# A change to a kernel

A Trainium2 kernel in Tile for eight cores. Each change is traced through the code before it is run; then its result is given, and at the end why.

## The inputs

From the reference program:

~~~python
kernel_name = 'mk_adaln_d1_jaxref_r8_0bcd7a'
~~~

The reference program's inputs, by name, type and shape, before any split over the cores:

~~~text
L0_attn_x: bfloat16 [2, 1024, 256]
L0_attn_W_qkvz: bfloat16 [12288, 256]
L0_attn_W_ba: bfloat16 [64, 256]
L0_attn_conv_w: bfloat16 [8192, 4]
L0_attn_dt_bias: bfloat16 [32]
L0_attn_A_log: bfloat16 [32]
L0_attn_norm_w: bfloat16 [128]
L0_attn_W_out: bfloat16 [256, 4096]
L0_ffn_gate_weight: bfloat16 [8, 256]
L0_ffn_gate_up_weights: bfloat16 [8, 352, 256]
L0_ffn_down_weights: bfloat16 [8, 256, 176]
L0_ffn_shared_gate_up: bfloat16 [704, 256]
L0_ffn_shared_down: bfloat16 [256, 352]
L0_c: bfloat16 [2, 256]
L0_wmod: bfloat16 [256, 1536]
~~~

## The kernel

This version passes the check below. Parts that the changes do not touch are left out, as marked.

~~~python
import math
import numpy as np
import ml_dtypes
import concourse.bass as bass
import concourse.tile as tile
from concourse import mybir
from concourse.kernels.custom_comms.mesh import (
    tile_mesh_allgather_device,
    tile_mesh_reducescatter_device,
)
F32 = mybir.dt.float32
BF = mybir.dt.bfloat16
U8 = mybir.dt.uint8
AF = mybir.ActivationFunctionType
OP = mybir.AluOpType
AX = mybir.AxisListType
ALL = ("core_a", "core_b", "hbm")
GROUPS = [list(range(8))]
def input_shard_spec():
    return {
        "L0_attn_W_qkvz": (ALL, None),
        "L0_attn_W_ba": (ALL, None),
        "L0_attn_dt_bias": (ALL,),
        "L0_attn_A_log": (ALL,),
        "L0_attn_W_out": (None, ALL),
    }
LEVELS = (2, 4, 8, 16, 32)
class PeClock:
    def __init__(self, eng):
        self.eng = eng
        self.t = 0.0
    def _add(self, k, m, n):
        c = max(n * 0.00052, 0.03)
        if k <= 64:
            c *= 0.5
        if m <= 64:
            c *= 0.5
        self.t += max(c, 0.009)
    def matmul(self, out, lhsT, rhs, **kw):
        n = 1
        for v in rhs.shape[1:]:
            n *= v
        self._add(lhsT.shape[0], lhsT.shape[1], n)
        return self.eng.matmul(out, lhsT, rhs, **kw)
    def transpose(self, out, in_, ident):
        self._add(in_.shape[0], in_.shape[1], in_.shape[0])
        return self.eng.transpose(out, in_, ident)
def _const_tables():
    p = np.arange(128)
    half = p // 64
    q = p % 64
    same = half[:, None] == half[None, :]
    ident = np.eye(128)
    ubd = same & (q[:, None] <= q[None, :])
    lbd = same & (q[:, None] > q[None, :])
    h0 = np.repeat((half == 0)[:, None], 128, 1)
    h1 = np.repeat((half == 1)[:, None], 128, 1)
    i = np.arange(64)
    neg = np.where(i[None, :] < q[:, None], -30000.0, 0.0)
    tri = (q[:, None] <= i[None, :])
    i64 = (q[:, None] == i[None, :])
    big = np.concatenate([ident, ubd, lbd, h0, h1, neg, tri, i64], axis=1).astype(ml_dtypes.bfloat16)
    masks = []
    for b in (1,) + LEVELS:
        blk = (q[:, None] // (2 * b) == i[None, :] // (2 * b))
        m = blk & ((q[:, None] // b) % 2 == 0) & ((i[None, :] // b) % 2 == 1)
        masks.append(m)
    m = np.stack(masks, axis=1).astype(np.uint8)
    flat = np.arange(1408) // 176
    sel = (flat[None, :] == np.arange(8)[:, None]).astype(ml_dtypes.bfloat16)
    return big, m.reshape(128, -1), sel
def kernel(tc: tile.TileContext, ins: dict, outs: list) -> None:
    nc = tc.nc
    V, A, G, T, SY = nc.vector, nc.scalar, nc.gpsimd, PeClock(nc.tensor), nc.sync
    x = ins["L0_attn_x"].rearrange("b s d -> (b s) d")
    wqkvz = ins["L0_attn_W_qkvz"]
    out = outs[0]
    big_np, mask_np, sel_np = _const_tables()
    big_d = nc.inline_tensor(big_np, name="cbig")
    mask_d = nc.inline_tensor(mask_np, name="cmask")
    sel_d = nc.inline_tensor(sel_np, name="csel")
    import contextlib
    es = contextlib.ExitStack()
    with es:
        cst = es.enter_context(tc.sbuf_pool(name="cst", bufs=1))
        gen = es.enter_context(tc.psum_pool(name="gen", bufs=2))
        tps = es.enter_context(tc.psum_pool(name="tps", bufs=1))
        rps = es.enter_context(tc.psum_pool(name="rps", bufs=1))
        gtp = es.enter_context(tc.sbuf_pool(name="gtp", bufs=1))
        sp = es.enter_context(tc.sbuf_pool(name="sp", bufs=2))
        kqp = es.enter_context(tc.sbuf_pool(name="kqp", bufs=3))
        stp = es.enter_context(tc.sbuf_pool(name="stp", bufs=2))
        tp1 = es.enter_context(tc.sbuf_pool(name="tp1", bufs=1))
        eap = contextlib.ExitStack()
        ap_ = eap.enter_context(tc.sbuf_pool(name="ap", bufs=1))
        esu = contextlib.ExitStack()
        su = esu.enter_context(tc.sbuf_pool(name="su", bufs=1))
        def gps(shape, dtype=F32):
            return gen.tile(shape, dtype, tag="p", name="p")
        def tb_(i, shape, dtype=F32):
            return tps.tile(shape, dtype, tag=f"t{i}", name=f"t{i}")
        trot = [0]
        def gpt(shape, dtype=F32):
            trot[0] = (trot[0] + 1) % 3
            return tb_(trot[0], shape, dtype)
        pid = SY.partition_id()
        A.preload_act_table_set("natural_log_exp_and_others")
        big = cst.tile([128, 832], BF, name="big")
        SY.dma_start(out=big[:, 0:128], in_=big_d[:, 0:128])
        ident = big[:, 0:128]
        ubd = big[:, 128:256]
        lbd = big[:, 256:384]
        h01 = [big[:, 384:512], big[:, 512:640]]
        negm = big[:, 640:704]
        tri = big[:, 704:768]
        i64 = big[:, 768:832]
        xin = su.tile([128, 16, 256], BF, name="xin")
        wq = su.tile([128, 12, 256], BF, name="wq")
        wmod = su.tile([128, 2, 1536], BF, name="wmod")
        def ld_x(s):
            for b in range(2):
                i = b * 8 + 2 * s
                SY.dma_start(out=xin[:, i:i + 2, :], in_=x[i * 128:(i + 2) * 128, :].rearrange("(t p) d -> p t d", p=128))
        def ld_mod(j):
            A.dma_start(out=wmod[:, :, j * 512:(j + 1) * 512], in_=ins["L0_wmod"][:, j * 512:(j + 1) * 512].rearrange("(k p) o -> p k o", p=128))
        csb = cst.tile([2, 256], BF, name="csb")
        G.dma_start(out=csb[:], in_=ins["L0_c"][:, :])
        ld_x(0)
        ld_mod(0)
        for k in range(2):
            A.dma_start(out=wq[:, 6 * k:6 * k + 6, :], in_=wqkvz[k * 768:(k + 1) * 768, :].rearrange("(t p) d -> p t d", p=128))
        SY.dma_start(out=big[:, 128:832], in_=big_d[:, 128:832])
        cw = cst.tile([128, 2, 4, 4], BF, name="cw")
        cwd = ins["L0_attn_conv_w"]
        SY.dma_start(out=cw[:, :, 0, :], in_=cwd[bass.ds(pid * 256, 256), :].rearrange("(k p) t -> p k t", p=128))
        SY.dma_start(out=cw[:, :, 1, :], in_=cwd[bass.ds(pid * 256 + 2048, 256), :].rearrange("(k p) t -> p k t", p=128))
        for k in range(2):
            SY.dma_start(out=cw[:, k, 2:4, :], in_=cwd[bass.ds(pid * 512 + 4096 + k * 256, 256), :].rearrange("(r p) t -> p r t", p=128))
        masks = cst.tile([128, 6, 64], U8, name="masks")
        G.dma_start(out=masks[:], in_=mask_d[:].rearrange("p (l i) -> p l i", l=6))
        wba = cst.tile([8, 256], BF, name="wba")
        G.dma_start(out=wba[:], in_=ins["L0_attn_W_ba"][:, :])
        dtb = cst.tile([128, 4], BF, name="dtb")
        alog = cst.tile([128, 4], BF, name="alog")
        G.dma_start(out=dtb[:], in_=ins["L0_attn_dt_bias"][:].partition_broadcast(128))
        G.dma_start(out=alog[:], in_=ins["L0_attn_A_log"][:].partition_broadcast(128))
        normw = cst.tile([128, 1], BF, name="normw")
        G.dma_start(out=normw[:], in_=ins["L0_attn_norm_w"][:].unsqueeze(1))
        wo = cst.tile([128, 2, 512], BF, name="wo")
        G.dma_start(out=wo[:], in_=ins["L0_attn_W_out"][:, :].rearrange("(k p) f -> p k f", p=128))
        for s in range(1, 4):
            ld_x(s)
        for j in (1, 2):
            ld_mod(j)
        ET = mybir.EngineType
        eman = contextlib.ExitStack()
        eman.enter_context(tc.manual_schedule(engines={ET.PE, ET.Activation, ET.DVE, ET.Pool}))
        eps5 = cst.tile([128, 1], F32, name="eps5")
        V.memset(eps5[:], 1e-5)
        epsk = cst.tile([128, 1], F32, name="epsk")
        V.memset(epsk[:], 1.28e-4)
        zero1 = cst.tile([128, 1], F32, name="zero1")
        V.memset(zero1[:], 0.0)
        one1 = cst.tile([128, 1], F32, name="one1")
        V.memset(one1[:], 1.0)
        half = cst.tile([128, 1], F32, name="half")
        V.memset(half[:], 0.5)
        mhalf = cst.tile([128, 1], F32, name="mhalf")
        V.memset(mhalf[:], -0.5)
        ones32 = cst.tile([128, 128], F32, name="ones32")
        V.memset(ones32[:], 1.0)
        ebase = cst.tile([128, 1], F32, name="ebase")
        V.memset(ebase[:], math.e)
        onesb = cst.tile([128, 1], BF, name="onesb")
        V.memset(onesb[:], 1.0)
        onesm = cst.tile([128, 128], F32, name="onesm")
        V.memset(onesm[:], 1.0 / 256.0)
        T1b = [cst.tile([128, 8, 2, 128], BF, name=f"T1b{i}") for i in range(2)]
        ATb = [cst.tile([128, 8, 2, 128], BF, name=f"ATb{i}") for i in range(2)]
        c32 = cst.tile([128, 2, 2], F32, name="c32")
        scf = cst.tile([128, 2, 2], F32, name="scf")
        sc = cst.tile([128, 2, 3, 2], BF, name="sc")
        def SC1():
            cps0 = gpt([128, 2, 2], BF)
            for kt in range(2):
                T.transpose(cps0[:, kt], csb[:, kt * 128:(kt + 1) * 128], big[0:2, 0:2])
            V.tensor_copy(c32[:], cps0[:])
            A.activation(scf[:], c32[:], AF.Exp, scale=-1.0)
        def SC2():
            V.tensor_scalar(scf[:], scf[:], 1.0, None, OP.add)
            V.reciprocal(scf[:], scf[:])
            V.tensor_tensor(out=scf[:], in0=scf[:], in1=c32[:], op=OP.mult)
            for j in range(3):
                V.tensor_copy(sc[:, :, j, :], scf[:])
                if j < 2:
                    V.tensor_tensor(out=scf[:], in0=scf[:], in1=sc[:, :, j, :], op=OP.subtract)
        mod = cst.tile([128, 6, 2, 2], F32, name="mod")
        modv = mod[:].rearrange("p a k b -> p (a k) b")
        def MODgen(j3):
            mps = gps([128, 4, 3, 2])
            for j in range(4):
                for kt in range(2):
                    T.matmul(mps[:, j].rearrange("p a b -> p (a b)"), wmod[:, kt, j3 * 512 + j * 128:j3 * 512 + (j + 1) * 128], sc[:, kt].rearrange("p a b -> p (a b)"), start=(kt == 0), stop=(kt == 1))
            mv3 = modv[:, j3 * 4:(j3 + 1) * 4]
            V.tensor_copy(mv3, mps[:, :, 2, :])
            V.tensor_tensor(out=mv3, in0=mv3, in1=mps[:, :, 1, :], op=OP.add)
            V.tensor_tensor(out=mv3, in0=mv3, in1=mps[:, :, 0, :], op=OP.add)
            for j in (1, 4):
                if j // 2 == j3:
                    V.tensor_scalar(mod[:, j], mod[:, j], 1.0, None, OP.add)
            for j in (2, 5):
                if j // 2 != j3:
                    continue
                mneg = cst.tile([128, 2, 2], F32, name=f"mneg{j}")
                V.tensor_scalar(mneg[:], mod[:, j], -1.0, None, OP.mult)
                V.tensor_tensor(out=mneg[:], in0=mneg[:], in1=mod[:, j], op=OP.max)
                V.tensor_scalar(mneg[:], mneg[:], 0.25, None, OP.max)
                msgn = cst.tile([128, 2, 2], F32, name=f"msgn{j}")
                V.tensor_scalar(msgn[:], mod[:, j], 0.0, 2.0, OP.is_ge, OP.mult)
                V.tensor_scalar(msgn[:], msgn[:], -1.0, None, OP.add)
                V.tensor_tensor(out=mod[:, j], in0=mneg[:], in1=msgn[:], op=OP.mult)
            yield
        WT = ap_.tile([128, 2, 1536], BF, name="WT")
        def WTR(g):
            for kt in range(2):
                ps = gps([128, 768], BF)
                for t in range(6):
                    T.transpose(ps[:, t * 128:(t + 1) * 128], wq[:, g * 6 + t, kt * 128:(kt + 1) * 128], ident)
                A.copy(WT[:, kt, g * 768:(g + 1) * 768], ps[:])
        diag = ap_.tile([128, 8, 4, 128], BF, name="diag")
        cw32 = cst.tile([128, 8, 4], F32, name="cw32")
        nexpA = cst.tile([128, 4], F32, name="nexpA")
        dtb32 = cst.tile([128, 4], F32, name="dtb32")
        WbaT = cst.tile([128, 2, 8], BF, name="WbaT")
        def SMALL():
            V.tensor_copy(cw32[:], cw[:].rearrange("p k c t -> p (k c) t"))
            V.tensor_copy(dtb32[:], dtb[:])
            A.activation(nexpA[:], alog[:], AF.Exp)
            V.tensor_scalar(nexpA[:], nexpA[:], -1.0, None, OP.mult)
            ps = gpt([128, 2, 8], BF)
            for kt in range(2):
                T.transpose(ps[:, kt, :], wba[:, kt * 128:(kt + 1) * 128], big[0:8, 0:8])
            V.tensor_copy(WbaT[:], ps[:])
        st6 = cst.tile([128, 16, 6], F32, name="st6")
        mv = cst.tile([128, 4, 4, 2], F32, name="mv")
        rstd = cst.tile([128, 4, 4], F32, name="rstd")
        hT = ap_.tile([128, 2, 16, 2, 64], BF, name="hT")
        xnp = esu.enter_context(tc.sbuf_pool(name="xnp", bufs=2))
        def STATS(s, js):
            for j in js:
                i = (j // 2) * 8 + 2 * s + j % 2
                V.bn_stats(st6[:, i, :], xin[:, i, :])
                V.bn_aggr(mv[:, s, j, :], st6[:, i, :])
        def RSTD(s):
            V.tensor_scalar(rstd[:, s], mv[:, s, :, 1], 1e-5, None, OP.add)
            G.tensor_tensor(out=rstd[:, s], in0=rstd[:, s], in1=mhalf[:].broadcast_to([128, 4]), op=OP.pow)
        def LNgen(s):
            xn = xnp.tile([128, 4, 256], BF, name="xn")
            for b in range(2):
                for k in range(2):
                    i = b * 8 + 2 * s + k
                    j = b * 2 + k
                    V.tensor_scalar(xn[:, j, :], xin[:, i, :], mv[:, s, j, 0:1], rstd[:, s, j:j + 1], OP.subtract, OP.mult)
            for kt in range(2):
                ps = gps([128, 2, 256], BF)
                for b in range(2):
                    for k in range(2):
                        T.transpose(ps[:, b, k * 128:(k + 1) * 128], xn[:, b * 2 + k, kt * 128:(kt + 1) * 128], ident)
                for b in range(2):
                    if b:
                        V.tensor_scalar(hT[:, kt, 4 * s:4 * s + 4, b, :], ps[:, b, :].rearrange("p (c t) -> p c t", c=4), mod[:, 1, kt, b:b + 1], mod[:, 0, kt, b:b + 1], OP.mult, OP.add)
                    else:
                        A.activation(hT[:, kt, 4 * s:4 * s + 4, b, :], ps[:, b, :].rearrange("p (c t) -> p c t", c=4), AF.Identity, bias=mod[:, 0, kt, b:b + 1], scale=mod[:, 1, kt, b:b + 1])
                yield
        beta = cst.tile([128, 32, 2], F32, name="beta")
        ghl = cst.tile([128, 2, 64], BF, name="ghl")
        ec = cst.tile([128, 4, 64], F32, name="ec")
        negeg = cst.tile([128, 64], F32, name="negeg")
        E = [cst.tile([128, 16, 64], BF, name=f"E{s}") for s in range(4)]
        def G1gen(s0, s1):
            n = 4 * (s1 - s0)
            us = slice(16 * s0, 16 * s1)
            bap = gps([128, n, 8])
            for c in range(n):
                for kt in range(2):
                    T.matmul(bap[:, c, :], hT[:, kt, 4 * s0 + c].rearrange("p b t -> p (b t)"), WbaT[:, kt, :], start=(kt == 0), stop=(kt == 1))
            ba = gtp.tile([128, n, 2, 2, 2], F32, name=f"ba{s0}")
            V.tensor_copy(ba[:].rearrange("p c k t r -> p c (k t r)"), bap[:])
            bq = ba[:, :, :, 0, :].rearrange("p c k r -> p (c k) r")
            bb = beta[:, 8 * s0:8 * s1, :]
            A.activation(bb, bq, AF.Exp, scale=-1.0)
            V.tensor_scalar(bb, bb, 1.0, None, OP.add)
            V.reciprocal(bb, bb)
            ax = gtp.tile([128, n, 4], F32, name=f"ax{s0}")
            V.tensor_tensor(out=ax[:].rearrange("p c (k r) -> p c k r", k=2), in0=ba[:, :, :, 1, :], in1=dtb32[:].rearrange("p (k r) -> p k r", k=2).unsqueeze(1).broadcast_to([128, n, 2, 2]), op=OP.add)
            an = gtp.tile([128, n, 4], F32, name=f"an{s0}")
            V.tensor_scalar(an[:], ax[:], -1.0, None, OP.mult)
            V.tensor_tensor(out=an[:], in0=an[:], in1=ax[:], op=OP.min)
            A.activation(an[:], an[:], AF.Exp)
            A.activation(an[:], an[:], AF.Ln, bias=one1[:])
            V.tensor_scalar(ax[:], ax[:], 0.0, None, OP.max)
            V.tensor_tensor(out=an[:], in0=an[:], in1=ax[:], op=OP.add)
            V.tensor_tensor(out=an[:], in0=an[:], in1=nexpA[:].unsqueeze(1).broadcast_to([128, n, 4]), op=OP.mult)
            gg = an[:].rearrange("p c f -> p (c f)")
            V.tensor_copy(ghl[:, 0, us], gg)
            V.tensor_tensor(out=ghl[:, 1, us], in0=gg, in1=ghl[:, 0, us], op=OP.subtract)
            yield
        def G2gen(s0, s1):
# ... lines 309 to 311 left out
            def mk_rh(s):
                rh = rhs[s] = gtp.tile([128, 16, 64], BF, name=f"rh{s % 2}")
                (V if s == 0 else G).tensor_tensor(out=rh[:], in0=tri.unsqueeze(1).broadcast_to([128, 16, 64]), in1=ghl[:, 0, 16 * s:16 * s + 16].unsqueeze(2).broadcast_to([128, 16, 64]), op=OP.mult)
# ... lines 315 to 332 left out
        nwn = cst.tile([128, 1], F32, name="nwn")
        WoT = cst.tile([128, 4, 256], BF, name="WoT")
        def DIAG(e, cs):
            for c in cs:
                for t in range(4):
                    e.tensor_scalar(diag[:, c, t, :], ident, cw32[:, c, t:t + 1], None, OP.mult)
        def WOgen():
            V.tensor_scalar(nwn[:], normw[:], -1.0, None, OP.mult)
            ps = gps([128, 4, 256], BF)
            for hd in range(4):
                for dt in range(2):
                    T.transpose(ps[:, hd, dt * 128:(dt + 1) * 128], wo[:, dt, hd * 128:(hd + 1) * 128], ident)
            V.tensor_scalar(WoT[:], ps[:], nwn[:], None, OP.mult)
            yield
        yT = cst.tile([128, 2, 4, 64], BF, name="yT")
        HALO = [cst.tile([128, 8, 2, 3], BF, name=f"halo{i}") for i in range(3)]
        XB, KQ, VT, ZS, KD, WTD, EPS2, PART = ({} for _ in range(8))
        XS = [None]
        done = {"W": set(), "C": set(), "T": set(), "D": set(), "CONV": set(), "V": set(), "Z": set()}
        def PROJgen(s):
            Xb = XB[s] = [tp1.tile([128, 2, 259], BF, name=f"Xb{c}") for c in range(8)]
# ... lines 354 to 366 left out
        def CONVgen(s):
            Xb = XB[s]
            kq = KQ[s] = [kqp.tile([128, 4, 2, 2, 64], BF, name=f"kq{k}") for k in range(2)]
            for k in range(2):
                for ty in (1, 0):
                    c = k * 4 + ty
                    ps = gps([128, 2, 256])
                    for t in range(4):
                        T.matmul(ps[:], diag[:, c, t, :], Xb[c][:, :, t:t + 256], start=(t == 0), stop=(t == 3))
                    A.activation(kq[k][:, :, 1 - ty], ps[:].rearrange("p b (c t) -> p c b t", c=4), AF.Silu)
                    if (k, ty) == (1, 0):
                        done["CONV"].add(s)
                    yield
        def Vgen(s):
            Xb = XB[s]
            while s >= 2 and s - 2 not in done["C"]:
                yield "wait"
            vt = VT[s] = sp.tile([128, 8, 2, 128], BF, name="vt")
            for c4 in range(4):
                ps = gps([128, 2, 2, 128])
                for k in range(2):
                    for r in range(2):
                        c = k * 4 + 2 + r
                        for t in range(4):
                            for b in range(2):
                                o0 = c4 * 64 + t
                                T.matmul(ps[b * 64:(b + 1) * 64, k, r, :], Xb[c][:, b, o0:o0 + 64], diag[:, c, t, :], start=(t == 0), stop=(t == 3))
                A.activation(vt[:, 2 * c4:2 * c4 + 2], ps[:], AF.Silu)
                yield
            done["V"].add(s)
        def Zgen(s):
            while s >= 2 and s - 2 not in done["D"]:
                yield "wait"
            zs = ZS[s] = sp.tile([128, 16, 128], BF, name="zs")
            for c4 in range(4):
                ps = gps([128, 2, 256])
                for k in range(2):
                    wcol = k * 768 + 512
                    for kt in range(2):
                        T.matmul(ps[:, k, :], hT[:, kt, 4 * s + c4].rearrange("p b t -> p (b t)"), WT[:, kt, wcol:wcol + 256], start=(kt == 0), stop=(kt == 1))
                A.activation(zs[:, 4 * c4:4 * c4 + 4].rearrange("p u d -> p (u d)"), ps[:].rearrange("p k f -> p (k f)"), AF.Silu)
                yield
            done["Z"].add(s)
        def second(ap, b):
            return ap.rearrange("p u (n t) -> p u n t", t=2 * b)[:, :, :, b:]
        def Tgen(s):
            kq = KQ[s]
            us = slice(16 * s, 16 * s + 16)
            sq = [tp1.tile([128, 4, 2, 2, 64], BF, name=f"sq{k}") for k in range(2)]
            for k in range(2):
                V.tensor_tensor(out=sq[k][:], in0=kq[k][:], in1=kq[k][:], op=OP.mult)
            X = tp1.tile([128, 8, 2, 64], BF, name="X")
# ... lines 419 to 427 left out
            KQs = tp1.tile([128, 8, 64], BF, name="KQs")
# ... lines 429 to 435 left out
            ss = tp1.tile([128, 8, 2], F32, name="ss")
            V.tensor_scalar(ss[:], ssp[:], 1.28e-4, None, OP.add)
            rk2 = tp1.tile([128, 8], F32, name="rk2")
            V.reciprocal(rk2[:], ss[:, :, 0])
            dinv = tp1.tile([128, 8], F32, name="dinv")
            G.tensor_tensor(out=dinv[:], in0=ss[:, :, 0], in1=half[:].broadcast_to([128, 8]), op=OP.pow)
            Xj = tp1.tile([128, 8, 2], F32, name="Xj")
            V.tensor_tensor(out=Xj[:], in0=beta[:, 8 * s:8 * s + 8, :], in1=rk2[:].unsqueeze(2).broadcast_to([128, 8, 2]), op=OP.mult)
            Xn = tp1.tile([128, 16], BF, name="Xn")
            V.tensor_scalar(Xn[:], Xj[:].rearrange("p q r -> p (q r)"), -1.0, None, OP.mult)
            E2 = tp1.tile([128, 8, 2, 64], BF, name="E2")
            V.tensor_tensor(out=E2[:].rearrange("p q r i -> p (q r) i"), in0=E[s][:], in1=Xn[:].unsqueeze(2).broadcast_to([128, 16, 64]), op=OP.mult)
            P = tp1.tile([128, 8, 2, 64], BF, name="P")
# ... lines 449 to 451 left out
            PT = tp1.tile([128, 8, 2, 64], BF, name="PT")
# ... lines 453 to 463 left out
            kT = sp.tile([128, 8, 128], BF, name="kT")
# ... lines 465 to 469 left out
            AT = ATb[s % 2]
            kd = KD[s] = sp.tile([128, 8, 2, 128], BF, name="kd")
            kdsc = tp1.tile([128, 8, 2], F32, name="kdsc")
            eps2 = EPS2[s] = sp.tile([128, 8], F32, name="eps2")
            for li, b2 in enumerate(LEVELS):
                nb = 64 // (2 * b2)
                XT = tp1.tile([128, 8, 2, 64], BF, name="XT")
                Vs = tp1.tile([128, 8, 2, 32], BF, name="Vs")
# ... lines 478 to 503 left out
                    V.tensor_scalar(eps2[:], ss[:, :, 1], 1.28e-4, None, OP.mult)
                elif li < 3:
                    b = li - 1
                    hb = slice(b * 64, (b + 1) * 64)
                    V.tensor_tensor(out=AT[hb, :, :, b * 64:(b + 1) * 64], in0=KQs[hb].unsqueeze(2).broadcast_to([64, 8, 2, 64]), in1=E2[hb], op=OP.mult)
                elif li == 3:
                    G.tensor_tensor(out=kd[:, :, 1, :], in0=kT[:], in1=kdsc[:, :, 1:2].broadcast_to([128, 8, 128]), op=OP.mult)
                    V.tensor_tensor(out=kd[:, :, 0, :], in0=kT[:], in1=kdsc[:, :, 0:1].broadcast_to([128, 8, 128]), op=OP.mult)
                yield
            T1 = T1b[s % 2]
            for b in range(2):
                hb = slice(b * 64, (b + 1) * 64)
                (V if b else G).tensor_tensor(out=T1[hb, :, :, b * 64:(b + 1) * 64], in0=X[hb], in1=dinv[hb].unsqueeze(2).unsqueeze(3).broadcast_to([64, 8, 2, 64]), op=OP.mult)
            XE = sp.tile([128, 8, 2, 64], BF, name="XE")
            V.tensor_tensor(out=XE[:].rearrange("p q r i -> p (q r) i"), in0=X[:].rearrange("p q r i -> p (q r) i"), in1=negeg[:, us].unsqueeze(2).broadcast_to([128, 16, 64]), op=OP.mult)
            done["T"].add(s)
            XS[0] = (Wgen(s, kT, XE), T.t + 2.5)
            yield 0.0
        def Wgen(s, kT, XE):
            Wt = WTD[s] = sp.tile([128, 8, 2, 2, 64], BF, name="Wt")
            for hf in range(2):
                wp_ = [gps([128, 4, 2, 64]) for b in range(2)]
                for qq in range(4):
                    q = 4 * hf + qq
                    for b in range(2):
                        hb = slice(b * 64, (b + 1) * 64)
                        T.matmul(wp_[b][:, qq].rearrange("p r i -> p (r i)"), kT[hb, q, :], XE[hb, q].rearrange("p r i -> p (r i)"), start=True, stop=True)
                A.copy(Wt[:, 4 * hf:4 * hf + 4, 0], wp_[0][:])
                V.tensor_copy(Wt[:, 4 * hf:4 * hf + 4, 1], wp_[1][:])
                yield 1.0
            done["W"].add(s)
        SST = [None]
        def Cgen(s):
            kq, vt, kd, Wt, T1, AT = KQ[s], VT[s], KD[s], WTD[s], T1b[s % 2], ATb[s % 2]
            PART[s] = sp.tile([128, 2, 4, 2, 64], BF, name="part")
            for c4 in range(4):
                first = s == 0 and c4 == 0
                S = SST[0]
                Sn = stp.tile([128, 2, 2, 2, 128], BF, name="S")
                u = 16 * s + 4 * c4
                uo = rps.tile([128, 2, 2, 128], F32, name="UO")
                for k in range(2):
                    q = c4 * 2 + k
                    for r in range(2):
                        T.matmul(uo[:, k, r, :], T1[:, q, r, :], vt[:, q, r, :], start=(k == 0 and r == 0), stop=(first and k == 1 and r == 1))
                if not first:
                    rp = rps.tile([128, 2, 2, 128], F32, name="R0")
                    for k in range(2):
                        for b in range(2):
                            T.matmul(rp[b * 64:(b + 1) * 64, k], kq[k][:, c4, 1, b, :], S[:, b, k], start=True, stop=True)
                    Rs = tp1.tile([128, 4, 128], BF, name="Rs")
                    V.tensor_tensor(out=Rs[:], in0=rp[:].rearrange("p k r d -> p (k r) d"), in1=negeg[:, u:u + 4].unsqueeze(2).broadcast_to([128, 4, 128]), op=OP.mult)
                    for k in range(2):
                        for r in range(2):
                            for b in range(2):
                                T.matmul(uo[b * 64:(b + 1) * 64, k, r, :], Wt[:, c4 * 2 + k, b, r, :], S[:, b, k, r, :], start=False, stop=(k == 1 and r == 1))
                Us = tp1.tile([128, 2, 2, 128], BF, name="Us")
                A.copy(Us[:], uo[:])
                SG = []
                if not first:
                    for b in range(2):
                        Sg = tp1.tile([128, 4, 128], BF, name=f"Sg{b}")
                        G.tensor_tensor(out=Sg[:], in0=S[:, b].rearrange("p k r d -> p (k r) d"), in1=ec[:, 2 + b, u:u + 4].unsqueeze(2).broadcast_to([128, 4, 128]), op=OP.mult)
                        SG.append(Sg)
                yield
                sb = [rps.tile([128, 2, 2, 128], F32, name=f"R{1 - b}") for b in range(2)]
                for k in range(2):
                    q = c4 * 2 + k
                    for r in range(2):
                        for b in range(2):
                            hb = slice(b * 64, (b + 1) * 64)
                            T.matmul(sb[b][:, k, r, :], kd[hb, q, r, :], Us[hb, k, r, :], start=True, stop=True)
                for b in range(2):
                    so = Sn[:, b].rearrange("p k r d -> p (k r) d")
                    si = sb[b][:].rearrange("p k r d -> p (k r) d")
                    if first:
                        V.tensor_copy(so, si)
                    else:
                        V.tensor_tensor(out=so, in0=si, in1=SG[b][:], op=OP.add)
                for k in range(2):
                    q = c4 * 2 + k
                    for r in range(2):
                        T.matmul(uo[:, k, r, :], AT[:, q, r, :], Us[:, k, r, :], start=True, stop=first)
                        if not first:
                            T.matmul(uo[:, k, r, :], ident, Rs[:, 2 * k + r, :], start=False, stop=True)
                O = stp.tile([128, 4, 128], BF, name="O", bufs=3)
                A.copy(O[:].rearrange("p (k r) d -> p k r d", k=2), uo[:])
                SST[0] = Sn
                if c4 == 3:
                    done["C"].add(s)
                Ds.append(Dgen(s, c4, O))
                yield
        Ds = []
        def Dgen(s, c4, O):
            while s not in done["Z"]:
                yield
            zs, eps2, part = ZS[s], EPS2[s], PART[s]
            sqj = stp.tile([128, 128], BF, name="sqj")
            ms = stp.tile([128, 2, 2], F32, name="ms")
            mf = ms[:].rearrange("p q r -> p (q r)")
            for j in range(4):
                A.activation(sqj[:], O[:, j, :], AF.Square, accum_out=mf[:, j:j + 1])
            yield
            V.scalar_tensor_tensor(ms[:], ms[:], 1.0 / 128.0, eps2[:, 2 * c4:2 * c4 + 2].unsqueeze(2).broadcast_to([128, 2, 2]), OP.mult, OP.add)
            G.tensor_tensor(out=mf, in0=mf, in1=mhalf[:].broadcast_to([128, 4]), op=OP.pow)
            yield
            yield
            og = stp.tile([128, 4, 128], BF, name="og")
            for j in range(4):
                V.scalar_tensor_tensor(og[:, j, :], O[:, j, :], mf[:, j:j + 1], zs[:, 4 * c4 + j, :], OP.mult, OP.mult)
            yield
            oT = stp.tile([128, 4, 128], BF, name="oT")
            ps = gps([128, 4, 128], BF)
            for hd in range(4):
                T.transpose(ps[:, hd, :], og[:, hd, :], ident)
            A.copy(oT[:], ps[:])
            yield
            ps = gps([128, 2, 2, 64])
            for dt in range(2):
                for hd in range(4):
                    T.matmul(ps[:, dt].rearrange("p b t -> p (b t)"), WoT[:, hd, dt * 128:(dt + 1) * 128], oT[:, hd, :], start=(hd == 0), stop=(hd == 3))
            V.tensor_tensor(out=part[:, :, c4], in0=ps[:], in1=mod[:, 2].unsqueeze(3).broadcast_to([128, 2, 2, 64]), op=OP.mult)
            if c4 == 3:
                tile_mesh_reducescatter_device(tc, yT[:, :, s, :], part[:].rearrange("p d c b t -> p d (c b t)"), "R p t (S c) -> S p t c", replica_groups=GROUPS, op=OP.add)
                done["D"].add(s)
            yield
        W = {}
        def Fgen():
            gu = ins["L0_ffn_gate_up_weights"]
            gw = pools["wp"].tile([8, 256], BF, name="gw")
            G.dma_start(out=gw[:], in_=ins["L0_ffn_gate_weight"][:, :])
            sel = pools["wp"].tile([8, 11, 128], BF, name="sel")
            G.dma_start(out=sel[:], in_=sel_d[:].rearrange("e (t p) -> e t p", t=11))
            xm = pools["wp"].tile([128, 2, 256], BF, name="xm")
            xr = x.rearrange("(m t) d -> t m d", t=64)
            for s in range(4):
                SY.dma_start(out=xm[(s % 2) * 64:(s % 2) * 64 + 64, s // 2, :], in_=xr[:, bass.ds((pid % 2) * 16 + pid // 2 + 4 * s, 1), :].rearrange("t m d -> t (m d)"))
            fl = pools["wp"].tile([128, 1], F32, name="fl")
            flag_d = nc.inline_tensor(np.repeat((np.arange(8) % 2 == 1).astype(np.float32)[:, None], 128, 1), name="cflag")
            SY.dma_start(out=fl[:], in_=flag_d[bass.ds(pid, 1), :].rearrange("o p -> p o"))
            FT = pools["wp"].tile([128, 2, 2, 1792], BF, name="FT")
            DT = pools["wp"].tile([128, 14, 256], BF, name="DT")
            G.memset(FT[:, :, :, 1760:1792], 0.0)
            G.memset(DT[96:128, 13, :], 0.0)
            sgu = ins["L0_ffn_shared_gate_up"]
            for t in range(14):
                rw = pools["rawp"].tile([128, 2, 256], BF, name="rw")
                n = 96 if t == 13 else 128
                for h in range(2):
                    if t >= 11:
                        SY.dma_start(out=rw[0:n, h, :], in_=sgu[h * 352 + (t - 11) * 128:h * 352 + (t - 11) * 128 + n, :])
                        continue
                    f0 = t * 128
                    while f0 < (t + 1) * 128:
                        e = f0 // 176
                        f1 = min((t + 1) * 128, (e + 1) * 176)
                        r0 = h * 176 + f0 - e * 176
                        SY.dma_start(out=rw[f0 - t * 128:f1 - t * 128, h, :], in_=gu[e, r0:r0 + f1 - f0, :])
                        f0 = f1
                ps = gps([128, 2, 2, 128], BF)
                for kt in range(2):
                    for h in range(2):
                        T.transpose(ps[:, kt, h, 0:n], rw[0:n, h, kt * 128:(kt + 1) * 128], big[0:n, 0:n])
                A.copy(FT[:, :, :, t * 128:t * 128 + n], ps[:, :, :, 0:n])
                yield
            dwr = pools["wp"].tile([128, 2, 1760], BF, name="dwr", tag="big")
            dw = ins["L0_ffn_down_weights"]
            for dt in range(2):
                SY.dma_start(out=dwr[:, dt, 0:1408].rearrange("p (e f) -> p e f", e=8), in_=dw[:, dt * 128:(dt + 1) * 128, :].rearrange("e p f -> p e f"))
                SY.dma_start(out=dwr[:, dt, 1408:1760], in_=ins["L0_ffn_shared_down"][dt * 128:(dt + 1) * 128, :])
            for g0 in range(0, 14, 4):
                g1 = min(14, g0 + 4)
                ps = gps([128, 4, 256], BF)
                for t in range(g0, g1):
                    n = 96 if t == 13 else 128
                    for dt in range(2):
                        T.transpose(ps[0:n, t - g0, dt * 128:(dt + 1) * 128], dwr[:, dt, t * 128:t * 128 + n], ident)
                nfull = min(g1, 13) - g0
                if nfull:
                    A.copy(DT[:, g0:g0 + nfull, :], ps[:, 0:nfull, :])
                if g1 == 14:
                    A.copy(DT[0:96, 13, :], ps[0:96, 13 - g0, :])
                yield
            gwT = pools["wp"].tile([128, 2, 8], F32, name="gwT")
            ps = gps([128, 2, 8], BF)
            for kt in range(2):
                T.transpose(ps[:, kt, :], gw[:, kt * 128:(kt + 1) * 128], big[0:8, 0:8])
            V.tensor_copy(gwT[:], ps[:])
            xmT = pools["wp"].tile([128, 2, 256], BF, name="xmT")
            xps = gps([128, 2, 256], BF)
            for dt in range(2):
                for k in range(2):
                    T.transpose(xps[:, dt, k * 128:(k + 1) * 128], xm[:, k, dt * 128:(dt + 1) * 128], ident)
            A.copy(xmT[:], xps[:])
            modb = pools["wp"].tile([128, 3, 2], F32, name="modb")
            V.tensor_tensor(out=modb[:], in0=mod[:, 3:6, :, 1], in1=mod[:, 3:6, :, 0], op=OP.subtract)
            V.scalar_tensor_tensor(modb[:], modb[:], fl[:], mod[:, 3:6, :, 0], OP.mult, OP.add)
            W.update(FT=FT, DT=DT, gwT=gwT, xmT=xmT, modb=modb, sel=sel)
        def FFN(s0, s1, gp_, bp_, yp_):
# ... lines 703 to 707 left out
            def ft(shape, dtype, name):
                return pools["fp"].tile(shape, dtype, name=name + sx)
# ... lines 710 to 745 left out
            CB, DL = [], []
# ... lines 747 to 777 left out
            act = pools["wp"].tile([128, 14, n], BF, name="act" + sx, tag="big" if n > 64 else "act1")
            ng = 512 // (2 * n)
            groups = [(a, min(a + ng, 11)) for a in range(0, 11, ng)] + [(a, min(a + ng, 14)) for a in range(11, 14, ng)]
            for t0, t1 in groups:
# ... lines 782 to 787 left out
                sg = pools["fpp"].tile([128, ng, n], BF, name="sg" + sx)
                A.activation(sg[:, 0:k], gp[:, 0:k, 0, :], AF.Silu)
                if t0 < 11:
# ... lines 791 to 793 left out
                    sg2 = pools["fpp"].tile([128, ng, n], BF, name="sg2" + sx)
# ... lines 795 to 802 left out
                    T.matmul(yp[:, dt], DT[:, t, dt * 128:(dt + 1) * 128], act[:, t, :], start=(t == 0), stop=(t == 13))
                V.scalar_tensor_tensor(y2[:, dt], yp[:, dt], modb[:, 2, dt:dt + 1], x2[:, dt], OP.mult, OP.add)
            yield
            rows = min(n, 128)
            fin = ft([rows, nt, 256], BF, "fin")
            if n % 128 and nt > 1:
                G.memset(fin[n % 128:128, nt - 1, :], 0.0)
            fps = bp_([rows, nt, 256], BF)
            for tt, (o, m) in enumerate(tiles):
                for dt in range(2):
                    T.transpose(fps[0:m, tt, dt * 128:(dt + 1) * 128], y2[:, dt, o:o + m], ident)
                V.tensor_copy(fin[0:m, tt], fps[0:m, tt])
            allf = pools["wp"].tile([rows, 8, nt * 256], BF, name="allf" + sx, tag="big" if n > 64 else "allf1")
            tile_mesh_allgather_device(tc, allf[:], fin[:].rearrange("p k d -> p (k d)"), "R p f -> S p R f", replica_groups=GROUPS)
            for s in range(s0, s1):
                j = s - s0
                h = (j % 2) * 64
                for b in range(2):
                    SY.dma_start(out=out[b, s * 256:(s + 1) * 256, :].rearrange("(c t) d -> t c d", c=4),
                                 in_=allf[h:h + 64].rearrange("p (c b) f -> p b c f", b=2)[:, b, :, (j // 2) * 256:(j // 2) * 256 + 256])
        def run(g):
            for _ in g:
                pass
        def adv(g):
            try:
                return next(g)
            except StopIteration:
                return "done"
        fz = cst.tile([128, 512], BF, name="fz")
        V.memset(fz[:], 0.0)
        def fill(n):
            fp_ = rps.tile([128, 512], F32, name="R1")
            for _ in range(n):
                T.matmul(fp_[:], fz[:, 0:128], fz[:], start=True, stop=True)
        fill(12)
        SC1()
        fill(6)
        SC2()
        for j in range(4):
            STATS(0, (j,))
        RSTD(0)
        WTR(0)
        fill(4)
        run(MODgen(0))
        fill(3)
        SMALL()
        run(LNgen(0))
        DIAG(V, (1, 0, 5, 4))
        WTR(1)
        fill(3)
        run(G1gen(0, 1))
        pg = PROJgen(0)
        for _ in range(4):
            adv(pg)
            fill(1)
        fill(4)
        run(G2gen(0, 1))
        fill(3)
        STATS(1, range(4))
        RSTD(1)
        run(CONVgen(0))
        for s in range(2, 4):
            STATS(s, range(4))
            RSTD(s)
        DIAG(V, (2, 3, 6, 7))
        for tl in (ATb[0], T1b[0], ATb[1], T1b[1]):
            G.memset(tl[:], 0.0)
        eman.close()
        def plan():
            yield from pg
            yield from LNgen(1)
            yield from Vgen(0)
            for s in range(2, 4):
                yield from LNgen(s)
            yield from G1gen(1, 4)
            p1 = PROJgen(1)
            g2 = G2gen(1, 4)
            for i in range(5):
                next(p1)
                yield
            next(g2)
            yield
            yield from p1
            yield from g2
            yield from CONVgen(1)
            yield from Zgen(0)
            yield from MODgen(1)
            yield from MODgen(2)
            yield from WOgen()
            esu.close()
            yield from Vgen(1)
            yield from Zgen(1)
            for s in range(2, 4):
                yield from PROJgen(s)
                yield from CONVgen(s)
                yield from Vgen(s)
                yield from Zgen(s)
            eap.close()
            pools["wp"] = es.enter_context(tc.sbuf_pool(name="wp", bufs=1, reuse_waits="tile"))
            pools["rawp"] = es.enter_context(tc.sbuf_pool(name="rawp", bufs=3, reuse_waits="tile"))
            pools["fp"] = es.enter_context(tc.sbuf_pool(name="fp", bufs=1, reuse_waits="tile"))
            pools["fpp"] = es.enter_context(tc.sbuf_pool(name="fpp", bufs=2, reuse_waits="tile"))
            yield from Fgen()
        pools = {}
        with tc.manual_schedule(engines={ET.PE, ET.Activation, ET.DVE}):
            DEF = {"T": 1.3, "C": 1.5, "D": 1.2, "X": 1.2, "P": 0.4, "W": 1.0}
            cur = {"T": None, "C": None, "W": None, "X": None, "P": [plan(), T.t]}
            nxt = {"T": 0, "C": 0}
            pend = []
            X1 = None
            alt = 0
            while len(done["D"]) < 4 or pend or Ds:
                for g in Ds:
                    pend.append([g, T.t + 1.2])
                Ds.clear()
                if XS[0] is not None:
                    cur["W"] = list(XS[0])
                    XS[0] = None
                if cur["T"] is None and nxt["T"] < 4 and nxt["T"] in done["CONV"] and (nxt["T"] < 2 or nxt["T"] - 2 in done["C"]):
                    cur["T"] = [Tgen(nxt["T"]), T.t + 0.5]
                    nxt["T"] += 1
                if cur["C"] is None and nxt["C"] < 4 and nxt["C"] in done["W"] and nxt["C"] in done["V"]:
                    cur["C"] = [Cgen(nxt["C"]), T.t + 0.6]
                    nxt["C"] += 1
                if cur["X"] is None and X1 is None and 2 in done["D"] and nxt["T"] > 3 and cur["T"] is None and "modb" in W:
                    X1 = FFN(0, 3, gpt, gpt, gpt)
                    cur["X"] = [X1, T.t + 6.0]
                order = [("T", cur["T"]), ("W", cur["W"]), ("C", cur["C"])]
                rest = [("D", d) for d in pend[:3]]
                if alt % 2:
                    order += [("P", cur["P"])] + rest + [("X", cur["X"])]
                else:
                    order += rest + [("X", cur["X"]), ("P", cur["P"])]
                order = [(k, e) for k, e in order if e is not None]
                pick = next(((k, e) for k, e in order if e[1] <= T.t), None)
                if pick is None:
                    pick = min(order, key=lambda ke: ke[1][1])
                    T.t = max(T.t, pick[1][1])
                k, e = pick
                if k in "DXP":
                    alt += 1
                r = adv(e[0])
                if r == "done":
                    if k == "D":
                        pend.remove(e)
                    else:
                        cur[k] = None
                else:
                    e[1] = T.t + (r if isinstance(r, float) else DEF[k])
            pl = cur["P"][0] if cur["P"] is not None else iter(())
            run(pl)
            if X1 is None:
                X1 = FFN(0, 3, gpt, gpt, gpt)
            run(X1)
        run(FFN(3, 4, gpt, gpt, gpt))
~~~

## The check

Each version is built for the chip and then run in the instruction-level simulator with its race detector on. The run must end, and the outputs must be finite and agree with the reference within bounds. A version can fail by a data race, a semaphore race, a deadlock, NaN or inf, wrong values, a read of memory that it has not written, or a refusal by the build. The simulator fills memory that was never written with NaN and refuses most reads of bytes that still belong to an earlier tile. Tile gives a tile its slot at its first write; tiles of one tag take their slots in the order in which the code first writes them, while other ready work may be reordered; a deadlock over slots is found when the kernel is built. The race detector takes semaphore waits and drains, with what follows from them, as order. Queue order serves between TensorE's matmuls and transposes, except in the row-tile case below; on another engine it does not order a compute instruction's write after an earlier compute instruction's read, whatever the distance. It also counts as data races, when nothing orders them, two engines on one PSUM bank and 32-partition quadrant, reads included; two matmuls from different row tiles of one tiling mode into one bank and quadrant; and two Pool instructions in which different Q7 cores both read or both write the same 16 partitions, the cores being counted from each operand's start partition. A wait on an engine's compute instruction covers its earlier compute instructions. Most reads of SBUF or PSUM bytes last written under another tensor's name are refused, padding included.

## Change 1, to the kernel above

~~~diff
--- before.py
+++ after.py
@@ -29,12 +29,17 @@
     def __init__(self, eng):
         self.eng = eng
         self.t = 0.0
+        self.mode = None
     def _add(self, k, m, n):
         c = max(n * 0.00052, 0.03)
         if k <= 64:
             c *= 0.5
         if m <= 64:
             c *= 0.5
+        mode = (k <= 64, m <= 64)
+        if mode != self.mode:
+            c += 0.11
+        self.mode = mode
         self.t += max(c, 0.009)
     def matmul(self, out, lhsT, rhs, **kw):
         n = 1
@@ -205,6 +210,7 @@
             V.tensor_copy(mv3, mps[:, :, 2, :])
             V.tensor_tensor(out=mv3, in0=mv3, in1=mps[:, :, 1, :], op=OP.add)
             V.tensor_tensor(out=mv3, in0=mv3, in1=mps[:, :, 0, :], op=OP.add)
+            yield 0.5
             for j in (1, 4):
                 if j // 2 == j3:
                     V.tensor_scalar(mod[:, j], mod[:, j], 1.0, None, OP.add)
@@ -214,9 +220,11 @@
                 mneg = cst.tile([128, 2, 2], F32, name=f"mneg{j}")
                 V.tensor_scalar(mneg[:], mod[:, j], -1.0, None, OP.mult)
                 V.tensor_tensor(out=mneg[:], in0=mneg[:], in1=mod[:, j], op=OP.max)
+                yield 0.5
                 V.tensor_scalar(mneg[:], mneg[:], 0.25, None, OP.max)
                 msgn = cst.tile([128, 2, 2], F32, name=f"msgn{j}")
                 V.tensor_scalar(msgn[:], mod[:, j], 0.0, 2.0, OP.is_ge, OP.mult)
+                yield 0.5
                 V.tensor_scalar(msgn[:], msgn[:], -1.0, None, OP.add)
                 V.tensor_tensor(out=mod[:, j], in0=mneg[:], in1=msgn[:], op=OP.mult)
             yield
@@ -586,7 +594,7 @@
                         T.matmul(uo[:, k, r, :], AT[:, q, r, :], Us[:, k, r, :], start=True, stop=first)
                         if not first:
                             T.matmul(uo[:, k, r, :], ident, Rs[:, 2 * k + r, :], start=False, stop=True)
-                O = stp.tile([128, 4, 128], BF, name="O", bufs=3)
+                O = stp.tile([128, 4, 128], BF, name="O", bufs=6)
                 A.copy(O[:].rearrange("p (k r) d -> p k r d", k=2), uo[:])
                 SST[0] = Sn
                 if c4 == 3:
@@ -598,8 +606,8 @@
             while s not in done["Z"]:
                 yield
             zs, eps2, part = ZS[s], EPS2[s], PART[s]
-            sqj = stp.tile([128, 128], BF, name="sqj")
-            ms = stp.tile([128, 2, 2], F32, name="ms")
+            sqj = stp.tile([128, 128], BF, name="sqj", bufs=1)
+            ms = stp.tile([128, 2, 2], F32, name="ms", bufs=6)
             mf = ms[:].rearrange("p q r -> p (q r)")
             for j in range(4):
                 A.activation(sqj[:], O[:, j, :], AF.Square, accum_out=mf[:, j:j + 1])
@@ -608,11 +616,11 @@
             G.tensor_tensor(out=mf, in0=mf, in1=mhalf[:].broadcast_to([128, 4]), op=OP.pow)
             yield
             yield
-            og = stp.tile([128, 4, 128], BF, name="og")
+            og = stp.tile([128, 4, 128], BF, name="og", bufs=3)
             for j in range(4):
                 V.scalar_tensor_tensor(og[:, j, :], O[:, j, :], mf[:, j:j + 1], zs[:, 4 * c4 + j, :], OP.mult, OP.mult)
             yield
-            oT = stp.tile([128, 4, 128], BF, name="oT")
+            oT = stp.tile([128, 4, 128], BF, name="oT", bufs=3)
             ps = gps([128, 4, 128], BF)
             for hd in range(4):
                 T.transpose(ps[:, hd, :], og[:, hd, :], ident)
~~~

### Trace

1. The diff, in order.
 - `PeClock`: a `mode` field; 0.11 is added when `(k <= 64, m <= 64)` changes. It is only Python bookkeeping in `T.t`, which decides emission order.
 - `MODgen`: three `yield 0.5` between DVE operations on `mod`, `mneg` and `msgn`.
 - `stp` tags: `O` 3 to 6, `sqj` 2 to 1, `ms` 2 to 6, `og` 2 to 3, `oT` 2 to 3.
 - No shape, PSUM tag, semaphore or operand is altered.

2. Clock. `mode` starts as None, so the first call adds 0.11 and later ones only on a change. `T.t` stays finite and increasing. With PE, Activation and DVE under `manual_schedule`, a different order is a different program, so each dependence must hold through a gate or a margin.

3. Does every consumer accept a float? In the prologue `run(MODgen(0))` ignores values. In `plan()`, `yield from MODgen(1)` passes 0.5 to the loop, where `e[1] = T.t + (r if isinstance(r, float) else DEF[k])` takes it.

4. Does a yield leave a PSUM tile half read? `mps` comes from `gps`, tag `p`, two slots. All three reads of `mps` precede the first `yield 0.5`; afterwards only SBUF tiles are touched. No `gen` slot is held over a yield. `mneg{j}` and `msgn{j}` have their own `cst` names for j = 2 and 5.

5. Who can read `mod` half built? Plane 0 and 1 are finished by `run(MODgen(0))` before `LNgen(0)`. Planes 3 to 5 are read for `modb` in `Fgen`, far later in `plan`. Plane 2 is read by `Dgen` in `in1=mod[:, 2]`. Formerly the call that did `done["Z"].add(0)` ran on through all of `MODgen(1)`, so no `Dgen` could begin before plane 2 was complete. Now that call stops at the first yield, with plane 2 unclamped.
 Count P calls with that call as 1: `MODgen(1)` stops at 1, 2, 3, 4 and plane 2 is final after call 4. `MODgen(2)` (j = 4, then 5) stops at 5 to 8. `WOgen`, which writes `WoT`, is call 9. Formerly it was call 3.

6. Can `Dgen(0, 0)` reach its last stage first? Its stages are squares; `ms` and pow; empty; `og`; `oT`; then `WoT` and `mod`. The last is the sixth call, five delays of 1.2 after the squares, so at least 6.0. P's nominal path to call 9 is 0.5+0.5+0.5+0.4+0.5+0.5+0.5+0.4 = 3.8. Plane 2 is final at 1.5 nominal, well before 6.0. For `WoT` the margin is 2.2 plus blocking.

7. Does blocking eat that margin? T, W and C precede both P and D. A C stage costs about 0.9: four matmuls of 0.067, eight of half that, and so on, plus switches; it returns after 1.5. T mostly returns after 1.3. Delays elapse while those stages run, so blocking adds only where a delay has already expired; D suffers it too. P and D alternate through `alt`, and the inner `MODgen` stages cost nothing on the clock, so when T and C are not due, P takes its turn soon after 0.5. At most about 3 of blocking is possible for P in the interval in the worst phase, where D is also pushed past 6.0. The order is therefore likely but not gated. If it failed, a read of unwritten `WoT` would follow.

8. `O`, six slots. Before `Z(0)` is done only `Cgen(0)` can run, since `Cgen(1)` needs `done["V"]` with 1, and `Vgen(1)` follows `WOgen`. So four O tiles at most wait on that gate, against six slots. Formerly three slots could have left the fourth `A.copy(O...)` on ACT before the squares that read slot 0 and must finish before it is free. The change widens that place. Later, C makes an O about every 4.8 while a D takes somewhat over 6, so two or three are alive.

9. `ms`, `og`, `oT`. Only `pend[:3]` are advanced, so three `Dgen` can be between stages. `og` and `oT` with three slots hold one each; six `ms` slots suffice. If D1 squares before D0, slots follow emission order and none is short. A fourth enters only after one of the three is removed, with its last reads already emitted.

10. `sqj`, one slot. Each writer is `A.activation(sqj[:], O[:, j, :], AF.Square, ...)` on ACT and nothing reads it. Formerly four writes already hit one tile in one stage. A new tile at the slot waits on ACT instructions emitted earlier on the same queue, so no wait points forward. Tile makes the ordering waits. The useful result is `mf`, in a separate tile.

11. Other slots under a shifted order. `kq` (three slots): `CONVgen(3)` follows `Vgen(2)`, which waits for 0 in `done["C"]`. `zs`: `Zgen(s)` waits for `done["D"]` of s-2. `ATb`, `T1b`, `kd`, `kT`, `Wt`: `Tgen(s)` waits for `done["C"]` of s-2, which follows W. `eps2` has two slots and its old reader is D, while the gate on its rewrite is C, not D; the write for s = 2 lies behind `CONVgen(2)`, many P calls after `Z(0)`. For s = 3 the write lies in `Tgen`'s level loop, whose earlier yields are partly left out; D's reading stage is its second, so a wide margin is likely.

12. Space. Growth per partition: `O` 3·1024, `og` 1024, `oT` 1024, `ms` about 128, `sqj` minus 256: 4992 bytes. The Trainium skill's SBUF page leaves about 208 KiB usable. For the early phase the printed tiles come to roughly 190 KiB. For the late phase, `wp` needs about 40 KiB in place of `ap` and `su`, plus `fp` tiles left out in `FFN`; that total cannot be formed.

13. PSUM and engines. No new bank or tag appears, and Pool still only touches SBUF in the changed stages. Matmul tile positions are as before.

14. Weighing. No certain fault appears. The riskiest access is the `WoT` and `mod[:, 2]` read in `Dgen`, now separated from `done["Z"]` by eight P calls instead of two; it is held by five D delays of 1.2 against 3.8 for P. Next come the unformed late space total and order-dependent slots such as `eps2`. The forecast is a pass, with an early `WoT` read or a space refusal as the leading alternatives.

Verdict before the run: it passes the check (chance of passing: 77 in 100).

### Result

The version read memory that it had not written, or went out of bounds.

~~~text
concourse.bass_interp.WorkerFailure: Worker process crashed during simulation: 1 (exit code 1), 2 (exit code 1), 3 (exit code 1), 4 (exit code 1), 5 (exit code 1), 6 (exit code 1), 7 (exit code 1), 8 (exit code 1)
Worker 1 raised RuntimeError: Attempt to read data for sbuf tensor WoT_220 (id: 55) accessed memory that's uninitialized
(The other workers' errors are in this exception's `raised`, and on stderr.)
~~~

## Trying a fix

Steps 6 and 7 found this: `WoT_220` is the `WoT` that `Dgen` multiplies before `WOgen`, P call 9, wrote it. The 3.8 against 6.0 was no gate. The last stage of `Dgen` needs one, which covers `mod[:, 2]` too, since `MODgen(1)` precedes `WOgen`.

~~~diff
--- before.py
+++ after.py
@@ -352,4 +352,5 @@
                     T.transpose(ps[:, hd, dt * 128:(dt + 1) * 128], wo[:, dt, hd * 128:(hd + 1) * 128], ident)
             V.tensor_scalar(WoT[:], ps[:], nwn[:], None, OP.mult)
+            done["WO"].add(0)
             yield
         yT = cst.tile([128, 2, 4, 64], BF, name="yT")
@@ -357,5 +358,5 @@
         XB, KQ, VT, ZS, KD, WTD, EPS2, PART = ({} for _ in range(8))
         XS = [None]
-        done = {"W": set(), "C": set(), "T": set(), "D": set(), "CONV": set(), "V": set(), "Z": set()}
+        done = {"W": set(), "C": set(), "T": set(), "D": set(), "CONV": set(), "V": set(), "Z": set(), "WO": set()}
         def PROJgen(s):
             Xb = XB[s] = [tp1.tile([128, 2, 259], BF, name=f"Xb{c}") for c in range(8)]
@@ -627,4 +628,6 @@
             A.copy(oT[:], ps[:])
             yield
+            while 0 not in done["WO"]:
+                yield
             ps = gps([128, 2, 2, 64])
             for dt in range(2):
~~~

The flag is set after the write of `WoT` is emitted, so neither operand can be read early. Waiting stages hold no `gen` tile, at most three `oT` slots, and at most four `O` tiles exist before `Vgen(1)`. P needs no `Dgen` before `WOgen`, and `alt` lets it take turns, so the loop ends. Still open is the order-dependent reuse of `eps2`, since the gate can shift the order. Chance of passing: 85 in 100.

The patched version passed the check.

The run confirms that `WoT` is now written before `Dgen` reads it; the patched version was not run on a chip. The patch cures the fault by a gate on `done["WO"]` and keeps the whole change. A `Dgen` that arrives early polls and keeps its place in `pend[:3]`. The same condition could stand in the opening loop `while s not in done["Z"]:`. No run tested the reuse of `eps2` alone.

## Why change 1 failed

Under `manual_schedule` the loop's order is the program's order, so the loop must emit a write before its read, by a gate or by an order of turns that cannot change. `Dgen` was gated only by `done["Z"]`, which says nothing of `WOgen`. Before the change `WOgen` came in P call 3, ahead of the sixth `Dgen` call. A chip would be harmed too (not run): the matmul, emitted first, has no earlier write to wait for and would multiply by whatever SBUF holds.

The trace in hindsight. Step 7 went wrong. Steps 5 and 6 had counted call 9 against the sixth `Dgen` call correctly, yet step 6 wrote the margin as "2.2 plus blocking", although blocking of P takes from the margin unless it delays D as much, and step 7 accepted "likely but not gated". It rested on nominal sums of delays, although a delay is only the earliest moment of a turn.

Its own figures already disagreed: up to about 3 of blocking exceeds the margin of 2.2, and no line bounds that 3. A C stage of about 0.9 outlasts P's 0.5, so each such stage can cost P a turn. Counting turns through `if alt % 2` and `alt += 1` gives roughly one P per D turn under load, hence about five or six more P calls, against the eight still needed after call 1, if the oldest `Dgen`, which `pend[:3]` lists first, takes the D turns. The exact interleaving is not printed. The same count suggests why three calls were safe before.

Step 14 ranked this access as the riskiest but offered a time margin where a gate was needed.

To carry over. When yields are added to a generator in a hand-ordered schedule, check that every reader of what the later generators write is gated on that write; if only turn order protects it, count turns under contention, not nominal delays.
